# A change to a kernel

A Trainium2 kernel in raw Bass. Each change is traced through the code before it is run; then its result is given, and at the end why.

## The kernel

This version passes the check below. Parts that the changes do not touch are left out, as marked.

~~~python
from contextlib import ExitStack
import concourse.bass as bass
from concourse import mybir
import numpy as np
STAGES = (0, 1, 2, 3, 4, 5, 6, 7)
ALU = mybir.AluOpType
ACT = mybir.ActivationFunctionType
AX = mybir.AxisListType
F32 = mybir.dt.float32
F32R = mybir.dt.float32r
BF16 = mybir.dt.bfloat16
U32 = mybir.dt.uint32
P = 128
B, S, D = 4, 512, 128
TPC = S // P
NT = B * TPC
T = B * S
H8, HD8 = 16, 8
LN_EPS = 1e-5
NEG = -1.0e30
def tiles(c, n=TPC):
    return bass.ds(c * n, n)
# ... lines 23 to 28 stand in the diff
    def did(self, ins):
        self.n += 1
        ins.then_inc(self.sem, 1)
        return self.n
    def wait(self, n=None):
        self.eng.wait_ge(self.sem, self.base + (self.n if n is None else n))
    def then(self, ins):
        self.did(ins)
        self.wait()
    def end(self):
        assert self.n == self.total, (self.sem, self.n, self.total)
class Shared:
    def __init__(self, nc, ctx, weights, extra):
        self.nc, self.weights, self.extra = nc, weights, extra
        self.x = ctx.enter_context(nc.sbuf_tensor("x_resid", [P, NT, D], F32))
        self.xnT = ctx.enter_context(nc.sbuf_tensor("xnT", [P, T], F32))
        self.ident = ctx.enter_context(nc.sbuf_tensor("ident", [P, P], F32))
        self.identb = ctx.enter_context(nc.sbuf_tensor("identb", [P, P], BF16))
        self.mhalf = ctx.enter_context(nc.sbuf_tensor("mhalf", [P, NT], F32))
        self.sems, self.old_sems, self.fresh, self.stale = ExitStack(), ExitStack(), [], []
        order = list(weights.values())
# ... lines 50 to 55 stand in the diff
            self.outs = nc.dram_tensor("expert_rows", [2 * T + SLOTS7, D], F32, kind="Internal").ap()
    def sem(self, name):
        s = self.sems.enter_context(self.nc.semaphore(name))
        self.fresh.append(s)
        return s
    def stage_over(self):
        self.old_sems.close()
        self.old_sems, self.sems = self.sems, ExitStack()
        self.stale, self.fresh = self.fresh, []
    def w(self, stage):
        buf = self.wbuf[list(self.weights).index(stage) % 2]
        out, at = {}, 0
        for name, rows, n in self.weights[stage][1]:
            out[name] = buf[0:rows, at:at + n]
            at += n
        return out
    def spare(self, ctx, name, stage, n):
        order = list(self.weights)
        at = order.index(stage) + 1
# ... lines 75 to 78 left out
        return ctx.enter_context(self.nc.sbuf_tensor(name, [P, n], F32))[:, :]
    def gen(self, w):
        out, at = {}, 0
# ... lines 82 to 89 left out
    def load_next(self, eng, stage):
        for s in self.stale:
            eng.sem_clear(s)
        order = list(self.weights)
        at = order.index(stage) + 1
        if at < len(order):
            self.load_weights(eng, order[at])
class LayerNorm:
    def __init__(self, sh, ctx, tag, ps=None, src=None, keep=None, affine=None, split=False):
# ... lines 99 to 103 left out
        self.sh, self.ps, self.keep, self.affine = sh, ps, keep, affine
        self.src = sh.x if src is None else src
        sb = lambda n, shape: ctx.enter_context(nc.sbuf_tensor(f"{tag}_{n}", shape, F32))
        sem = lambda n: sh.sem(f"{tag}_{n}")
# ... lines 108 to 110 left out
        self.xn = keep if keep is not None else sb("ln_xn", [P, 2, TPC, D])
        self.s_stats, self.s_mv = sem("ln_stats_done"), sem("ln_moments_done")
        self.s_eps, self.s_rstd = sem("ln_eps_added"), sem("ln_rstd_done")
        self.s_xn, self.s_T, self.ready = sem("ln_scaled"), sem("ln_transposed"), sem("xnT_ready")
# ... lines 115 to 133 left out
    def stats_of(self, dve, c):
        nc = self.sh.nc
        for t in range(c * TPC, (c + 1) * TPC):
            nc.vector.bn_stats(self.stats[:, t, :], self.src[:, t, :]).then_inc(self.s_stats, 1)
        for t in range(c * TPC, (c + 1) * TPC):
            dve.wait_ge(self.s_stats, t + 1)
            nc.vector.bn_aggr(self.mv[:, t, :], self.stats[:, t, :]).then_inc(self.s_mv, 1)
    def scaled(self, dve, c):
        dve.wait_ge(self.s_rstd, c + 1)
        if c >= 2 and self.keep is None:
            dve.wait_ge(self.s_T, c - 1)
        for i in range(TPC):
            t = c * TPC + i
            self.sh.nc.vector.tensor_scalar(self.xn_tile(c, i), self.src[:, t, :], self.mv[:, t, 0:1],
                                            self.rstd[:, t:t + 1], ALU.subtract, ALU.mult).then_inc(self.s_xn, 1)
# ... lines 149 to 159 left out
    def rstd_of(self, pool, c):
        nc = self.sh.nc
        ts = slice(c * TPC, (c + 1) * TPC)
        pool.wait_ge(self.s_mv, (c + 1) * TPC)
        nc.gpsimd.tensor_scalar(self.rstd[:, ts], self.mv[:, ts, 1], LN_EPS, 1.0,
                                ALU.add, ALU.mult).then_inc(self.s_eps, 1)
        pool.wait_ge(self.s_eps, c + 1)
        nc.gpsimd.tensor_tensor(self.rstd[:, ts], self.rstd[:, ts], self.sh.mhalf[:, ts],
                                ALU.pow).then_inc(self.s_rstd, 1)
    def turned(self, pe, c, ps=None):
        if ps is None:
            ps = self.ps[c % 2]
            if c >= 2:
                pe.wait_ge(self.ready, c - 1)
        for i in range(TPC):
            pe.wait_ge(self.s_xn, c * TPC + i + 1)
            last = self.sh.nc.tensor.transpose(ps[:, i * P:(i + 1) * P], self.xn_tile(c, i),
                                               self.sh.ident[:, :])
        last.then_inc(self.s_T, 1)
    def copied(self, act, c, ps=None):
        nc = self.sh.nc
        act.wait_ge(self.s_T, c + 1)
        dst, ps = self.sh.xnT[:, c * S:(c + 1) * S], self.ps[c % 2][:, :] if ps is None else ps
# ... lines 183 to 203 left out
class SplitWeights:
    def __init__(self, sh, ctx, tag, pieces):
        self.nc, self.tag, self.pieces, self.parts = sh.nc, tag, pieces, []
        for n, piece in enumerate(pieces):
            self.parts.append([ctx.enter_context(sh.nc.sbuf_tensor(f"{tag}_w{n}_{m}", [P, piece.shape[1]], F32R))
# ... lines 209 to 218 left out
def ranks(nc, st, rank, s, before, gt, eq, parts=(0, 1, 2)):
# ... lines 220 to 230 left out
def make_before(nc, pool, before, e, sem):
    nc.gpsimd.memset(before[:, :, :], 1.0).then_inc(sem, 1)
    pool.wait_ge(sem, 1)
    nc.gpsimd.affine_select(out=before[:, :, :], in_=before[:, :, :], compare_op=ALU.is_gt, fill=0.0,
                            base=0, pattern=[[1, e], [-1, e]], channel_multiplier=0).then_inc(sem, 1)
# ... lines 236 to 242 left out
def gated_linear_attention(sh, stage, heads=4, dk=32, dv=64, rank=32, gate_norm=32.0, rms_eps=1e-5):
    nc, w, tag = sh.nc, sh.w(stage), f"s{stage}"
    E, W = heads * dv, P // TPC
# ... lines 246 to 249 left out
    with ExitStack() as ctx:
        sb = lambda m, shape, dt=F32: ctx.enter_context(nc.sbuf_tensor(f"{tag}_{m}", shape, dt))
        sem = lambda m: sh.sem(f"{tag}_{m}")
        bank = lambda m, n=1: ctx.enter_context(nc.psum_tensor(f"{tag}_{m}", [P, n, S], F32))
        odd = [bank(f"odd_jobs{i}")[:, 0, :] for i in range(2)]
        ps_a, ps_o = bank("pair_products", heads), bank("o", 2)
        ln = LayerNorm(sh, ctx, tag, [ps_o[:, 0, :], ps_o[:, 1, :]])
        qT, kT, b = sb("qT", [P, 2, S]), sb("kT", [P, 2, S]), sb("decay_sums", [P, 2, S])
        gk, z, soft, g = sb("gk", [rank, S]), sb("z", [P, S]), sb("softplus", [P, S]), sb("log_decay", [P, S])
        v, gate = sb("v", [P, 2, TPC, E]), sb("gate", [P, 2, TPC, E])
# ... lines 260 to 268 left out
        tri = sb("tri", [P, P])
# ... lines 270 to 275 left out
        turn = sb("wait_carrier", [P, 1])
        masks = sb("masks", [P, len(low) + 1, W])
        s_const, s_mask = sem("constants_made"), sem("mask_steps")
# ... lines 279 to 290 left out
        s_y, s_x = sem("y_ready"), sem("x_updated")
# ... lines 292 to 322 left out
        part = lambda k: slice(k * TPC * heads // 2, (k + 1) * TPC * heads // 2)
# ... lines 324 to 335 left out
        block = ctx.enter_context(nc.Block())
        @block.sync
        def _(sp):
            sh.load_next(sp, stage)
            for c in range(B):
                if c < 2:
                    sp.wait_ge(s_cleared, c + 1)
                sp.wait_ge(s_qk, 2 * c + 1)
                for h in range(heads):
                    rows = slice(h * dk, (h + 1) * dk)
                    sp.dma_start(qx[rows, c % 2, h, :], qT[rows, c % 2, :]).then_inc(s_qx[c % 2], 16)
# ... lines 347 to 704 left out
        def _(dve):
# ... lines 706 to 908 left out
                else:
                    mean_square_half(0)
                    mean_square_half(1)
            gated_half(0)
# ... lines 913 to 923 stand in the diff
    n = TPC * groups
    assert g == 4
    by_group = lambda a: a.rearrange("p t (h k) -> p (t h) k", h=groups)
    region = lambda k, m: small[:, k, 0:TPC * m].rearrange("p (t m) -> p t m", t=TPC)
    s4 = by_group(s).rearrange("p n (a b) -> p n a b", a=2)
    pmax, psum = (small[:, k, 0:2 * n].rearrange("p (n a) -> p n a", a=2) for k in (0, 1))
    best, pair, grank, allowed = (small[:, k, 0:n] for k in (2, 3, 4, 5))
    masked, rank, total = region(0, e), region(1, e), region(2, 1)
# ... lines 932 to 942 left out
    if part == 2:
        wide = allowed.unsqueeze(2).broadcast_to([P, n, g])
        st.then(nc.vector.tensor_tensor(by_group(masked), by_group(s), wide, ALU.mult))
        st.then(nc.vector.scalar_tensor_tensor(out=by_group(masked), in0=wide, scalar=-1.0, in1=by_group(masked),
                                               op0=ALU.add, op1=ALU.add))
    if part in (2, 3, 4):
        ranks(nc, st, rank, masked, before[:, :, :], gt[:, :, :, :], eq[:, :, :, :], (part - 2,))
    if part == 5:
        st.then(nc.vector.scalar_tensor_tensor(out=masked, in0=rank, scalar=top - 0.5, in1=s,
                                               op0=ALU.is_lt, op1=ALU.mult))
        st.then(nc.vector.tensor_reduce(total, masked, AX.X, ALU.add))
# ... lines 954 to 960 stand in the diff
    n_shared = f_shared // P
    route_steps = sum(part_steps)
    n_parts = len(part_steps)
    units = n_exp * f_exp // P + n_shared
    total = B * units
    K, LAG, DEEP = 3 * n_exp, 3, 4
    with ExitStack() as ctx:
        sb = lambda n, shape, dt=F32: ctx.enter_context(nc.sbuf_tensor(f"{tag}_{n}", shape, dt))
        sem = lambda n: sh.sem(f"{tag}_{n}")
        bank = lambda n, shape=(P, S), dt=F32: ctx.enter_context(nc.psum_tensor(f"{tag}_{n}", list(shape), dt))
# ... lines 971 to 974 left out
        ps_route = bank("route")
        ps_combT = ps_route[:, 256:512].bitcast(BF16)
        ln = LayerNorm(sh, ctx, tag, [ps_comb[0], ps_yT], split=True)
# ... lines 978 to 981 left out
        silu = sb("silu", [P, 2, S])
        gated = sb("gated", [P, 2, S])
        hidden = sb("hidden", [P, DEEP, S])
        hid_hi, hid_lo = (sb(f"hidden_{m}", [P, DEEP, S], F32R) for m in ("hi", "lo"))
        yT = sb("yT_in_sbuf", [P, S])
        comb = sb("comb", [P, TPC, n_exp])
# ... lines 988 to 992 left out
        small = sb("small", [P, 6, TPC * n_exp])
        pick = sb("pick", [P, n_exp], BF16)
        sel = sb("sel", [P, units - n_shared, P], BF16)
        before = sb("before", [P, n_exp, n_exp], BF16)
        gt = sb("gt", [P, TPC, n_exp, n_exp], BF16)
        eq = sb("eq", [P, TPC, n_exp, n_exp], BF16)
        s_pick, s_sel, s_before, s_zero = sem("pick_made"), sem("sel_made"), sem("before_made"), sem("parts_cleared")
        s_logits, s_scores = sem("logits_ready"), sem("scores_ready")
        s_route = sem("route_steps")
        s_partsT, s_combT = sem("parts_transposed"), sem("combT_ready")
        s_up, s_silu = sem("gate_up_ready"), sem("silu_ready")
# ... lines 1004 to 1009 stand in the diff
        def gated_before(n):
            c, u = divmod(n, units)
            return c * (units - n_shared) + max(u - n_shared, 0)
# ... lines 1013 to 1018 stand in the diff
            for part in range(3):
                pool.wait_ge(s_pick, part + 1)
                nc.gpsimd.affine_select(out=pick[:, :], in_=pick[:, :], compare_op=ALU.not_equal, fill=1.0,
                                        base=-part * n_exp, pattern=[[-1, n_exp]],
                                        channel_multiplier=1).then_inc(s_pick, 1)
# ... lines 1024 to 1028 left out
            split.gpsimd(pool, range(2, 3))
            ln.rstd_of(pool, 3)
            split.gpsimd(pool, range(3, 6))
            for n in range(total):
# ... lines 1033 to 1038 stand in the diff
        @block.tensor
        def _(pe):
            pe.wait_ge(sh.wsem[stage], 16)
            def logits(first, n):
                pe.wait_ge(ln.ready, first + n)
                out = ps_logits(first, n)
                for t in range(n * TPC):
                    at = (first * TPC + t) * P
                    last = nc.tensor.matmul(out[:, t, :], sh.xnT[:, at:at + P], w["router"], start=True, stop=True)
                last.then_inc(s_logits, 1)
            def gate_up(n):
# ... lines 1050 to 1161 left out
        def _(dve):
# ... lines 1163 to 1186 left out
            dve.wait_ge(s_before, 2)
# ... lines 1188 to 1192 left out
            for n in range(total):
                c, u = divmod(n, units)
                dve.wait_ge(s_silu, n + 1)
                if n >= DEEP:
                    dve.wait_ge(s_lo, n - DEEP + 1)
                if u < n_shared:
                    nc.vector.tensor_tensor(hidden[:, n % DEEP, :], silu[:, n % 2, :], ps_up[n % 2][:, :],
                                            ALU.mult).then_inc(s_hidden, 1)
                else:
                    nc.vector.tensor_tensor(gated[:, n % 2, :], silu[:, n % 2, :], ps_up[n % 2][:, :],
                                            ALU.mult).then_inc(s_gated, 1)
                    dve.wait_ge(s_gated, gated_before(n) + 1)
                    nc.vector.tensor_tensor(hidden[:, n % DEEP, :], gated[:, n % 2, :], ps_comb[n % 2][:, :],
                                            ALU.mult).then_inc(s_hidden, 1)
# ... lines 1207 to 1210 left out
                        dve.wait_ge(s_scores, 2)
                    dve.wait_ge(s_partsT, c + 1)
                    route_part(c + 1, u - 1)
# ... lines 1214 to 1219 stand in the diff
    with ExitStack() as ctx:
        sb = lambda m, shape, dt=F32: ctx.enter_context(nc.sbuf_tensor(f"{tag}_{m}", shape, dt))
        sem = lambda m: sh.sem(f"{tag}_{m}")
        bank = lambda m, shape=(P, S): ctx.enter_context(nc.psum_tensor(f"{tag}_{m}", list(shape), F32))
        ps_a = [bank(f"a{i}") for i in range(2)]
        ps_b = [bank(f"b{i}") for i in range(2)]
        ps_y = [bank(f"y{i}", (P, TPC, D)) for i in range(2)]
        ps_t = [bank(f"t{i}") for i in range(2)]
        ln = LayerNorm(sh, ctx, tag, ps_t, split=True)
        wt = [w[name].rearrange("p (k o) -> p k o", k=n) for name in ("h1", "h2")]
        split = SplitWeights(sh, ctx, tag, [w["w1"], w["w2"]] + [m[:, k, :] for m in wt for k in range(n)])
        silu = sb("silu", [P, 2, S])
# ... lines 1232 to 1236 left out
        s_up, s_silu, s_h0 = sem("gate_up_ready"), sem("silu_ready"), sem("h0_ready")
# ... lines 1238 to 1240 left out
        s_y, s_x = sem("y_summed"), sem("x_updated")
        clear = 7 in sh.weights
        if clear:
            empty = sb("empty_slots", [P, SLOTS7 // P, D + 1])
            empty_i = sb("empty_int", [P, SLOTS7 // P], mybir.dt.int32)
        s_empty = sem("empty_slots_made")
        block = ctx.enter_context(nc.Block())
        @block.sync
        def _(sp):
            sh.load_next(sp, stage)
            if clear:
                sp.wait_ge(s_empty, 3)
                sp.dma_start(sh.disp[0:SLOTS7].rearrange("(p r) d -> p r d", p=P), empty[:, :, :]).then_inc(
                    sh.slots_cleared, 16)
                sp.dma_start(sh.outs[0:2 * T].rearrange("(p r) d -> p r d", p=P), empty[:, :, 0:D]).then_inc(
                    sh.slots_cleared, 16)
                sp.wait_ge(sh.slots_cleared, 32)
# ... lines 1258 to 1420 left out
        for name, lag, part in TEMPLATE:
# ... lines 1422 to 1431 left out
def causal_attention(sh, stage, ctx, ln, probs, p1, p2, po, pm, wst, qk_bias, s_wst, wv, wo, v_bias, o_bias, scale,
                     before_scalar, before_vector, before_tensor, norm_gpsimd, after_norm_gpsimd, hs=None, extra=None, later_scalar=None, out_ready=None):
    nc, tag = sh.nc, f"s{stage}"
    SLOTS = 3
    sb = lambda m, shape, dt=F32: ctx.enter_context(nc.sbuf_tensor(f"{tag}_{m}", shape, dt))
    sem = lambda m: sh.sem(f"{tag}_{m}")
# ... lines 1438 to 1445 left out
    wide = sb("max_wide", [P, 2, TPC, 4, 32])
# ... lines 1447 to 1456 left out
    s_oq, s_turn = sem("o_quad_in_sbuf"), sem("o_quad_transposed")
    s_rec, s_norm = sem("recip_done"), sem("o_normalised")
    s_oT, s_oTs, s_y, s_x = sem("o_transposed"), sem("oT_in_sbuf"), sem("y_ready"), sem("x_updated")
# ... lines 1460 to 1463 left out
    block = ctx.enter_context(nc.Block())
# ... lines 1465 to 1470 left out
    def _(sp):
        if extra:
            sp.dma_start(extra[0], extra[1]).then_inc(extra[2], 16)
        sh.load_next(sp, stage)
# ... lines 1475 to 1480 left out
        nc.gpsimd.affine_select(out=mask[:, S - P:], in_=mask[:, S - P:], compare_op=ALU.is_ge, fill=NEG,
                                base=0, pattern=[[-1, P]], channel_multiplier=1).then_inc(s_mask, 1)
# ... lines 1483 to 1587 left out
        def turn(q):
            pe.wait_ge(s_oq, q + 1)
            for i in range(TPC):
                last = nc.tensor.transpose(po[:, i * P:(i + 1) * P], oq[:, i * P:(i + 1) * P], sh.ident[:, :])
            last.then_inc(s_turn, 1)
# ... lines 1593 to 1664 left out
        st = Steps(dve, s_setup, 0, SETUP)
# ... lines 1666 to 1745 left out
def low_rank_attention(sh, stage):
    nc, w, tag = sh.nc, sh.w(stage), f"s{stage}"
    R = 64
    with ExitStack() as ctx:
        bank = lambda m, shape=(P, S): ctx.enter_context(nc.psum_tensor(f"{tag}_{m}", list(shape), F32))
# ... lines 1751 to 1756 left out
        ln = LayerNorm(sh, ctx, tag, p1, split=True)
# ... lines 1758 to 1791 left out
        flat = [[part[:, k, :, :, :].rearrange("p h r d -> p (h r d)") for part in wst] for k in range(2)]
# ... lines 1793 to 1799 left out
    width = sum(n for _, n in L2_SEGMENTS)
    with ExitStack() as ctx:
        bank = lambda m, shape=(P, S): ctx.enter_context(nc.psum_tensor(f"{tag}_{m}", list(shape), F32))
        sem = lambda m: sh.sem(f"{tag}_{m}")
# ... lines 1804 to 1811 left out
        ln = LayerNorm(sh, ctx, tag, p1, src=sh.hs, affine=(w["ln1_g"], w["ln1_b"]), split=True)
# ... lines 1813 to 1816 left out
        flat = probs[:, :, :, :].rearrange("p a x n -> p (a x n)")
# ... lines 1818 to 1821 left out
        first = sum(m for _, m in L2_SEGMENTS[:2])
# ... lines 1823 to 1894 left out
def generated_mlp(sh, stage, hid=512):
# ... lines 1896 to 1899 left out
        sb = lambda m, shape, dt=F32: ctx.enter_context(nc.sbuf_tensor(f"{tag}_{m}", shape, dt))
        sem = lambda m: sh.sem(f"{tag}_{m}")
        bank = lambda m, shape=(P, S): ctx.enter_context(nc.psum_tensor(f"{tag}_{m}", list(shape), F32))
        ps_h = [bank(f"h{i}") for i in range(4)]
        ps_y = [bank(f"y{i}", (P, TPC, D)) for i in range(2)]
        ps_t = [bank(f"t{i}") for i in range(2)]
        ln = LayerNorm(sh, ctx, tag, ps_t, src=sh.hs, affine=(w["ln2_g"], w["ln2_b"]))
        h = sb("h", [P, 4, S])
        s_h, s_gelu, s_y, s_x, s_bias = (sem("h_summed"), sem("h_ready"), sem("y_summed"), sem("x_updated"),
                                         sem("bias_added"))
        block = ctx.enter_context(nc.Block())
        @block.gpsimd
        def _(pool):
            for c in range(B):
                ln.rstd_of(pool, c)
            for c in range(B):
                pool.wait_ge(ln.s_xn, (c + 1) * TPC)
                ts = slice(c * TPC, (c + 1) * TPC)
                nc.gpsimd.tensor_tensor(sh.x[:, ts, :], sh.x[:, ts, :],
                                        gen["cm_b"].unsqueeze(1).broadcast_to([P, TPC, D]), ALU.add).then_inc(s_bias, 1)
# ... lines 1920 to 1968 left out
        sh.hs = ctx.enter_context(nc.sbuf_tensor("hs", [P, NT, D], F32))
# ... lines 1970 to 1982 left out
        first = [("v", 0, u) for u in range(2, 2 * TPC)] if g == 0 else []
# ... lines 1984 to 1995 left out
def full_attention(sh, stage, heads=16, dh=64):
# ... lines 1997 to 2060 left out
        def _(sp):
            sh.load_next(sp, stage)
# ... lines 2063 to 2312 left out
def dispatched_ffn(sh, stage, n_exp=8, hid=512, top=2):
# ... lines 2314 to 2316 left out
    U = top * NT
# ... lines 2318 to 2320 left out
    with ExitStack() as ctx:
# ... lines 2322 to 2328 left out
        ROW = D + 1
# ... lines 2330 to 2470 left out
            def turn(e):
                pe.wait_ge(s_rows[e % 3], 16 * (e // 3 + 1))
                if e >= 2:
                    pe.wait_ge(s_rowsT, e - 1)
                for i in range(n_slot):
                    last = nc.tensor.transpose(ps_t[e % 2][:, i * P:(i + 1) * P], rows[:, e % 3, i, 0:D], sh.ident[:, :])
                last.then_inc(s_turn, 1)
# ... lines 2478 to 2563 left out
            def give_slots(c):
                ts = slice(c * TPC, (c + 1) * TPC)
                dve.wait_ge(s_count, c + 1)
                within = ps_count[c % 2][:, 0:TPC * K16].rearrange("p (t k e) -> p t k e", t=TPC, k=top)
                st.then(nc.vector.tensor_tensor(slot_of[:, ts, :, :], within, every(run[:, :, :], TPC), ALU.add))
                st.did(nc.vector.tensor_tensor(run[:, :, :], run[:, :, :], ps_count[c % 2][:, TPC * K16:(TPC + 1) * K16].rearrange(
                    "p (k e) -> p k e", k=top), ALU.add))
                keep(ts, 0).then_inc(s_idx, 1)
# ... lines 2572 to 2640 left out
def program(nc, x_in, weights, extra, out):
    with ExitStack() as ctx:
        sh = Shared(nc, ctx, weights, extra)
        sem = lambda n: ctx.enter_context(nc.semaphore(n))
        s_x, s_zero, s_id, s_half, s_out = (sem("x_loaded"), sem("ident_cleared"), sem("ident_made"),
                                            sem("mhalf_made"), sem("x_stored"))
        with nc.Block() as block:
            @block.sync
            def _(sp):
                for c in range(B):
                    sp.dma_start(sh.x[:, c * TPC:(c + 1) * TPC, :],
                                 x_in[c].rearrange("(t p) d -> p t d", p=P)).then_inc(s_x, 16)
                sh.load_weights(sp, list(weights)[0])
                sp.wait_ge(s_x, 16 * B)
            @block.gpsimd
            def _(pool):
                nc.gpsimd.memset(sh.mhalf[:, :], -0.5).then_inc(s_half, 1)
                for n, m in enumerate((sh.ident, sh.identb)):
                    nc.gpsimd.memset(m[:, :], 0.0).then_inc(s_zero, 1)
                    pool.wait_ge(s_zero, n + 1)
                    nc.gpsimd.affine_select(out=m[:, :], in_=m[:, :], compare_op=ALU.not_equal, fill=1.0,
                                            base=0, pattern=[[-1, P]], channel_multiplier=1).then_inc(s_id, 1)
# ... lines 2663 to 2665 left out
        with nc.Block() as block:
            @block.sync
            def _(sp):
                for c in range(B):
                    sp.dma_start(out[c].rearrange("(t p) d -> p t d", p=P),
                                 sh.x[:, c * TPC:(c + 1) * TPC, :]).then_inc(s_out, 16)
                sp.wait_ge(s_out, 16 * B)
        sh.old_sems.close()
# ... lines 2674 to 2680 stand in the diff
    6: full_attention,
    7: dispatched_ffn,
}
def _t(a):
    import numpy as np
    return np.moveaxis(a, -1, 0).reshape(a.shape[-1], -1)
def _fold(a):
    k = a.shape[0] // P
    return a.reshape(k, P, -1).transpose(1, 0, 2).reshape(P, -1)
# ... lines 2690 to 2699 left out
def _layout(stage, a):
    import numpy as np
    cat = lambda *parts: np.concatenate(parts, axis=1)
# ... lines 2703 to 2706 left out
    if stage == 1:
        down = cat(_fold(_t(a["w2_s"])), _fold(a["w2_e"].transpose(0, 2, 1).reshape(-1, D)))
        return [("router", _t(a["w_gate"])), ("gate", cat(_t(a["w1_s"]), _t(a["w1_e"]))),
                ("up", cat(_t(a["w3_s"]), _t(a["w3_e"]))), ("down", down)]
    if stage == 2:
        factor = np.concatenate([a["q_a"].transpose(2, 0, 1).reshape(64, -1), a["k_a"].transpose(2, 0, 1).reshape(64, -1)])
        other = np.concatenate([a["q_b"].transpose(1, 0, 2).reshape(64, -1), a["k_b"].transpose(1, 0, 2).reshape(64, -1)])
# ... lines 2714 to 2722 stand in the diff
            return cat(_t(a["ca_" + p + "_w"]), _stacked(ca_b[:2 * D]), _rows(ca_b[2 * D:]),
                       _t(a["cp_" + p + "_w"]), _rows(a["cp_" + p + "_b"]), _t(a["cf_" + p + "_w"]), _col(cf_b),
                       _fold(_t(a["cm_" + p + "_w"])), _rows(a["cm_" + p + "_b"]))
# ... lines 2726 to 2749 left out
def kernel(**inputs):
# ... lines 2751 to 2755 left out
    x_in = nc.dram_tensor("x_in", [B, S, D], F32, kind="ExternalInput").ap()
# ... lines 2757 to 2776 left out
~~~

## The check

Each version is built for the chip and then run in the instruction-level simulator with its race detector on. The run must end, and the outputs must be finite and agree with the reference within bounds. A version can fail by a data race, a semaphore race, a deadlock, NaN or inf, wrong values, a read of memory that it has not written, or a refusal by the build. The simulator fills memory that was never written with NaN and refuses most reads of bytes that still belong to an earlier tile. The race detector takes semaphore waits and drains, with what follows from them, as order. Queue order serves between TensorE's matmuls and transposes, except in the row-tile case below; on another engine it does not order a compute instruction's write after an earlier compute instruction's read, whatever the distance. It also counts as data races, when nothing orders them, two engines on one PSUM bank and 32-partition quadrant, reads included; two matmuls from different row tiles of one tiling mode into one bank and quadrant; and two Pool instructions in which different Q7 cores both read or both write the same 16 partitions, the cores being counted from each operand's start partition. A wait on an engine's compute instruction covers its earlier compute instructions. Most reads of SBUF or PSUM bytes last written under another tensor's name are refused, padding included.

## Change 1, to the kernel above

~~~diff
--- before.py
+++ after.py
@@ -23,6 +23,10 @@
 def cols(c, n=S):
     return bass.ds(c * n, n)
 SLOTS7 = 2 * T
+SORT_TILES = T // P + 7
+SORT_ROWS = 8 * T + 1024
+SORT_CLEARS = 9
+NO_TOKEN = 1.0e6
 class Steps:
     def __init__(self, eng, sem, base, total):
         self.eng, self.sem, self.base, self.total, self.n = eng, sem, base, total, 0
@@ -50,6 +54,12 @@
         width = [max([w.shape[1] for w, _ in order[i::2]] or [1]) for i in range(2)]
         self.wbuf = [ctx.enter_context(nc.sbuf_tensor(f"wbuf{i}", [P, width[i]], F32)) for i in range(2)]
         self.wsem = {s: ctx.enter_context(nc.semaphore(f"weights_loaded_{s}")) for s in weights}
+        if 3 in weights:
+            self.fields_cleared = ctx.enter_context(nc.semaphore("fields_cleared"))
+            self.sorted_put = ctx.enter_context(nc.semaphore("sorted_rows_put"))
+            self.sorted_stored = ctx.enter_context(nc.semaphore("sorted_y_stored"))
+            self.by_expert = nc.dram_tensor("rows_by_expert", [SORT_ROWS, D + 1], F32, kind="Internal").ap()
+            self.by_token = nc.dram_tensor("rows_by_token", [T + SORT_TILES * P, D], F32, kind="Internal").ap()
         if 7 in weights:
             self.slots_cleared = ctx.enter_context(nc.semaphore("slots_cleared"))
             self.disp = nc.dram_tensor("dispatched", [SLOTS7 + 2 * T, D + 1], F32, kind="Internal").ap()
@@ -913,11 +923,6 @@
             gated_half(1)
             residual_half(0)
             residual_half(1)
-def route_top1(nc, st, part, s, comb, before, gt, eq, small):
-    rank = small[:, 0, :].rearrange("p (t e) -> p t e", t=TPC)
-    ranks(nc, st, rank, s, before[:, :, :], gt[:, :, :, :], eq[:, :, :, :], (part,))
-    if part == 3:
-        st.then(nc.vector.tensor_scalar(comb, rank, 0.5, None, ALU.is_lt))
 def route_groups(nc, st, part, s, comb, before, gt, eq, small, groups=4, top_groups=2, top=4):
     e = s.shape[2]
     g = e // groups
@@ -954,7 +959,6 @@
         st.then(nc.vector.tensor_scalar(total, total, 1e-6, None, ALU.add))
         st.then(nc.vector.reciprocal(total, total))
         st.then(nc.vector.tensor_tensor(comb, masked, total.broadcast_to([P, TPC, e]), ALU.mult))
-ROUTE_TOP1_STEPS = (1, 2, 2, 1, 5)
 ROUTE_GROUPS_STEPS = (5, 6, 3, 2, 2, 5, 5)
 def routed_ffn(sh, stage, n_exp, f_exp, f_shared, score_func, route, part_steps):
     nc, w, tag = sh.nc, sh.w(stage), f"s{stage}"
@@ -1004,6 +1008,10 @@
         s_gated, s_hidden = sem("gated_done"), sem("hidden_ready")
         s_hi, s_lo = sem("hidden_hi_ready"), sem("hidden_lo_ready")
         s_down, s_yT, s_turned, s_x = sem("down_done"), sem("yT_copied"), sem("y_turned"), sem("x_updated")
+        clear = 3 in sh.weights
+        if clear:
+            empty = sb("empty_rows", [P, NT, D + 1])
+        s_empty = sem("empty_rows_made")
         block = ctx.enter_context(nc.Block())
         def ps_logits(c, n):
             return ps_route[:, c * TPC * n_exp:(c + n) * TPC * n_exp].rearrange("p (t e) -> p t e", e=n_exp)
@@ -1013,6 +1021,13 @@
         @block.sync
         def _(sp):
             sh.load_next(sp, stage)
+            if clear:
+                sp.wait_ge(s_empty, 2)
+                for at in range(0, SORT_ROWS, T):
+                    n = min(T, SORT_ROWS - at) // P
+                    sp.dma_start(sh.by_expert[at:at + n * P].rearrange("(p r) d -> p r d", p=P),
+                                 empty[:, 0:n, :]).then_inc(sh.fields_cleared, 16)
+                sp.wait_ge(sh.fields_cleared, 16 * SORT_CLEARS)
         @block.gpsimd
         def _(pool):
             nc.gpsimd.memset(pick[:, :], 0.0).then_inc(s_pick, 1)
@@ -1033,6 +1048,9 @@
                 if n % UPP == 0 and n < units - 2 * UPP:
                     block_no = n // UPP + 2
                     split.gpsimd(pool, range(3 * block_no, 3 * block_no + 3))
+                if n == units and clear:
+                    nc.gpsimd.memset(empty[:, :, 0:D], 0.0).then_inc(s_empty, 1)
+                    nc.gpsimd.memset(empty[:, :, D], NO_TOKEN).then_inc(s_empty, 1)
                 pool.wait_ge(s_hi, n + 1)
                 nc.gpsimd.tensor_tensor(hid_lo[:, n % DEEP, :], hidden[:, n % DEEP, :],
                                         hid_hi[:, n % DEEP, :].bitcast(F32), ALU.subtract).then_inc(s_lo, 1)
@@ -1214,6 +1232,355 @@
                 if u == LAG + 1 and c >= 1:
                     update(c - 1)
             update(B - 1)
+def sorted_ffn(sh, stage, n_exp=8, f_exp=256, f_shared=256):
+    nc, w, tag = sh.nc, sh.w(stage), f"s{stage}"
+    n_f, n_sh = f_exp // P, f_shared // P
+    assert n_f == 2 and n_sh == 2
+    J, WIDE, RING = SORT_TILES, 3 * f_exp, 6
+    n_each = n_exp * TPC
+    with ExitStack() as ctx:
+        sb = lambda m, shape, dt=F32: ctx.enter_context(nc.sbuf_tensor(f"{tag}_{m}", shape, dt))
+        sem = lambda m: sh.sem(f"{tag}_{m}")
+        bank = lambda m: ctx.enter_context(nc.psum_tensor(f"{tag}_ps_{m}", [P, S], F32))
+        ps_t = [bank(f"turned{i}") for i in range(2)]
+        ps_gu = [bank(f"gate_up{i}") for i in range(2)]
+        ps_h = [bank(f"hidden{i}") for i in range(2)]
+        ps_route, ps_y = bank("route"), bank("y")
+        ps_out = [ps_route, ps_y]
+        xn = sb("xn", [P, NT, D + 1])
+        ln = LayerNorm(sh, ctx, tag, ps_t, keep=xn[:, :, 0:D])
+        ones, tri = sb("ones", [P, P], BF16), sb("tri", [P, P], BF16)
+        before = sb("before", [P, n_exp, n_exp])
+        AT_RUN, AT_LIMIT = n_exp, 2 * n_exp
+        AT_J = AT_LIMIT + n_exp * NT
+        AT_ROW = AT_J + J
+        AT_SPARE = AT_ROW + J
+        AT_TOKEN = AT_SPARE + J
+        numbers_i = sb("numbers_int", [P, AT_TOKEN + NT], mybir.dt.int32)
+        numbers = sb("numbers", [P, AT_TOKEN])
+        top, best = sb("top", [P, TPC]), sb("best", [P, TPC])
+        val = sb("val", [P, TPC, n_exp])
+        chosen = sb("chosen", [P, NT, n_exp], BF16)
+        slot_of, picked = sb("slot_of", [P, TPC, n_exp]), sb("picked", [P, TPC, n_exp])
+        where, idx = sb("where", [P, NT]), sb("idx", [P, NT], U32)
+        filled, n_tiles = sb("filled", [P, n_exp, NT]), sb("n_tiles", [P, n_exp])
+        ahead, first = sb("ahead", [P, n_exp, n_exp]), sb("first_tile", [P, n_exp])
+        step = sb("row_step", [P, n_exp])
+        past, moved = sb("past", [P, J, n_exp - 1]), sb("moved", [P, J, n_exp - 1])
+        table, table_i = sb("table", [P, 2, J]), sb("table_int", [P, 2, J], mybir.dt.int32)
+        silu_s, hid_s = sb("shared_silu", [P, n_sh, S]), sb("shared_hidden", [P, 2, n_sh, S])
+        rows, rowsT = sb("rows", [P, RING, D + 1]), sb("rowsT", [P, 3, P])
+        place_i = sb("place_int", [P, J], U32)
+        silu_e, hid_e = sb("silu", [P, 2, f_exp]), sb("hidden", [P, 2, f_exp])
+        hidT = sb("hiddenT", [P, 2, f_exp])
+        y = sb("y", [P, J, D])
+        back = sb("back", [P, NT, D])
+        run = numbers[:, AT_RUN:AT_LIMIT]
+        s_const, s_before, s_int, s_number = sem("constants_made"), sem("before_made"), sem("numbers_made"), sem("numbers_ready")
+        s_route = sem("route_steps")
+        s_logits, s_chosen, s_count = sem("logits_ready"), sem("choices_ready"), sem("counts_ready")
+        s_idx, s_table, s_put = sem("idx_ready"), sem("table_ready"), sh.sorted_put
+        s_up, s_silu, s_hid = sem("shared_gate_up_ready"), sem("shared_silu_ready"), sem("shared_hidden_ready")
+        s_sdown, s_x = sem("shared_down_done"), sem("x_updated")
+        s_rows = [sem(f"rows_loaded{i}") for i in range(RING)]
+        s_turn, s_rowsT, s_gu = sem("rows_transposed"), sem("rowsT_ready"), sem("gate_up_ready")
+        s_esilu, s_hide, s_hturn, s_hidT = sem("silu_ready"), sem("hidden_ready"), sem("hidden_transposed"), sem("hiddenT_ready")
+        s_down, s_y, s_placed, s_out = sem("down_done"), sem("y_ready"), sem("places_ready"), sh.sorted_stored
+        s_back = [sem(f"rows_back{c}") for c in range(B)]
+        block = ctx.enter_context(nc.Block())
+        def ps_logits(c):
+            return ps_t[c % 2][:, 0:n_each].rearrange("p (t e) -> p t e", t=TPC)
+        def ps_count(c):
+            return (ps_y, ps_route)[c % 2][:, 0:n_each + n_exp]
+        @block.sync
+        def _(sp):
+            sh.load_next(sp, stage)
+            sp.wait_ge(s_table, 1)
+            _, at = nc.values_load_multi_w_load_instructions(
+                table_i[0:1, 1, :], engines=[mybir.EngineType.SP], min_val=0, max_val=SORT_ROWS - P,
+                skip_runtime_bounds_check_because="the rows are counted from tiles of tokens, at most so many")
+            sp.wait_ge(s_put, 16 * NT)
+            for j in range(J):
+                if j >= RING:
+                    sp.wait_ge(s_turn, j - RING + 1)
+                    sp.wait_ge(s_placed, j - RING + 1)
+                sp.dma_start(rows[:, j % RING, :], sh.by_expert[bass.ds(at[j], P), :]).then_inc(s_rows[j % RING], 16)
+            sp.wait_ge(s_out, 16 * J)
+            for c in range(B):
+                sp.dma_start(back[:, tiles(c), :], sh.by_token[c * S:(c + 1) * S].rearrange(
+                    "(t p) d -> p t d", p=P)).then_inc(s_back[c], 16)
+        @block.gpsimd
+        def _(pool):
+            part = lambda at, n: numbers_i[:, at:at + n]
+            nc.gpsimd.iota(part(0, n_exp), pattern=[[-1, n_exp]], base=n_exp, channel_multiplier=0).then_inc(s_int, 1)
+            nc.gpsimd.iota(part(AT_RUN, n_exp), pattern=[[T, n_exp]], base=0, channel_multiplier=0).then_inc(s_int, 1)
+            nc.gpsimd.iota(part(AT_TOKEN, NT), pattern=[[P, NT]], base=0, channel_multiplier=1).then_inc(s_int, 1)
+            ln.rstd_of(pool, 0)
+            nc.gpsimd.iota(part(AT_LIMIT, n_exp * NT), pattern=[[T, n_exp], [P, NT]], base=0,
+                           channel_multiplier=0).then_inc(s_int, 1)
+            nc.gpsimd.iota(part(AT_J, J), pattern=[[1, J]], base=0, channel_multiplier=0).then_inc(s_int, 1)
+            nc.gpsimd.iota(part(AT_ROW, J), pattern=[[P, J]], base=0, channel_multiplier=0).then_inc(s_int, 1)
+            nc.gpsimd.iota(part(AT_SPARE, J), pattern=[[P, J]], base=T, channel_multiplier=1).then_inc(s_int, 1)
+            nc.gpsimd.memset(ones[:, :], 1.0).then_inc(s_const, 1)
+            nc.gpsimd.memset(tri[:, :], 1.0).then_inc(s_const, 1)
+            ln.rstd_of(pool, 1)
+            pool.wait_ge(s_const, 2)
+            nc.gpsimd.affine_select(out=tri[:, :], in_=tri[:, :], compare_op=ALU.is_gt, fill=0.0, base=0,
+                                    pattern=[[1, P]], channel_multiplier=-1).then_inc(s_const, 1)
+            ln.rstd_of(pool, 2)
+            make_before(nc, pool, before, n_exp, s_before)
+            ln.rstd_of(pool, 3)
+            pool.wait_ge(sh.fields_cleared, 16 * SORT_CLEARS)
+            for c in range(B):
+                pool.wait_ge(s_idx, c + 1)
+                for t in range(c * TPC, (c + 1) * TPC):
+                    nc.gpsimd.indirect_dma_start(sh.by_expert, bass.IndirectOffsetOnAxis(ap=idx[:, t:t + 1], axis=0),
+                                                 xn[:, t, :], None).then_inc(s_put, 16)
+            for j in range(J):
+                pool.wait_ge(s_placed, j + 1)
+                pool.wait_ge(s_y, j + 1)
+                nc.gpsimd.indirect_dma_start(sh.by_token, bass.IndirectOffsetOnAxis(ap=place_i[:, j:j + 1], axis=0),
+                                             y[:, j, :], None).then_inc(s_out, 16)
+        @block.tensor
+        def _(pe):
+            pe.wait_ge(sh.wsem[stage], 16)
+            def logits(c):
+                pe.wait_ge(ln.ready, c + 1)
+                for i in range(TPC):
+                    at = (c * TPC + i) * P
+                    last = nc.tensor.matmul(ps_logits(c)[:, i, :], sh.xnT[:, at:at + P], w["router"], start=True, stop=True)
+                last.then_inc(s_logits, 1)
+            def count(c):
+                pe.wait_ge(s_chosen, c + 1)
+                if c == 0:
+                    pe.wait_ge(s_const, 3)
+                if c >= 2:
+                    pe.wait_ge(s_idx, c - 1)
+                ps, n = ps_count(c), n_each
+                flat = chosen[:, tiles(c), :].rearrange("p t e -> p (t e)")
+                nc.tensor.matmul(ps[:, 0:n], tri[:, :], flat, start=True, stop=False, skip_group_check=True)
+                for i in range(1, TPC):
+                    nc.tensor.matmul(ps[:, i * n_exp:n], ones[:, :], flat[:, 0:n - i * n_exp], start=False,
+                                     stop=(i == TPC - 1), skip_group_check=True)
+                for i in range(TPC):
+                    last = nc.tensor.matmul(ps[:, n:n + n_exp], ones[:, :], flat[:, i * n_exp:(i + 1) * n_exp],
+                                            start=(i == 0), stop=(i == TPC - 1), skip_group_check=True)
+                last.then_inc(s_count, 1)
+            def shared_up(c, f):
+                pe.wait_ge(ln.ready, c + 1)
+                if c:
+                    pe.wait_ge(s_hid, (c - 1) * n_sh + f + 1)
+                for m, ps in zip(("gate", "up"), (ps_gu, ps_h)[f]):
+                    last = nc.tensor.matmul(ps[:, :], w[m][:, f * P:(f + 1) * P], sh.xnT[:, cols(c)], start=True, stop=True)
+                last.then_inc(s_up, 1)
+            def shared_down(c):
+                pe.wait_ge(s_hid, (c + 1) * n_sh)
+                pe.wait_ge(*((s_x, c) if c else (s_idx, B - 1)))
+                for i in range(TPC):
+                    for f in range(n_sh):
+                        last = nc.tensor.matmul(ps_y[:, i * P:(i + 1) * P], hid_s[:, c % 2, f, i * P:(i + 1) * P],
+                                                w["down"][:, f * P:(f + 1) * P], start=(f == 0 and i == 0),
+                                                stop=(f == n_sh - 1), skip_group_check=True)
+                last.then_inc(s_sdown, 1)
+            for c in range(2):
+                ln.turned(pe, c)
+                logits(c)
+            count(0)
+            shared_up(0, 0)
+            pe.wait_ge(s_chosen, 1)
+            ln.turned(pe, 2)
+            logits(2)
+            count(1)
+            shared_up(0, 1)
+            pe.wait_ge(s_chosen, 2)
+            ln.turned(pe, 3)
+            logits(3)
+            count(2)
+            shared_up(1, 0)
+            count(3)
+            shared_down(0)
+            shared_up(1, 1)
+            shared_down(1)
+            for c in range(2, B):
+                for f in range(n_sh):
+                    shared_up(c, f)
+                shared_down(c)
+            pe.wait_ge(s_table, 1)
+            _, at = nc.values_load_multi_w_load_instructions(
+                table_i[0:1, 0, :], engines=[mybir.EngineType.PE], min_val=0, max_val=(n_exp - 1) * WIDE,
+                skip_runtime_bounds_check_because="each is the number of experts that lie before, times their width")
+            def turn(j):
+                pe.wait_ge(s_rows[j % RING], 16 * (j // RING + 1))
+                pe.wait_ge(*((s_rowsT, j - 1) if j >= 2 else (s_chosen, B)))
+                nc.tensor.transpose(ps_t[j % 2][:, 0:P], rows[:, j % RING, 0:D], sh.ident[:, :]).then_inc(s_turn, 1)
+            def gate_up(j):
+                pe.wait_ge(s_rowsT, j + 1)
+                pe.wait_ge(*((s_hide, j - 1) if j >= 2 else (s_hid, B * n_sh)))
+                nc.tensor.matmul(ps_gu[j % 2][:, :], rowsT[:, j % 3, :], w["experts"][:, bass.ds(at[j], 2 * f_exp)],
+                                 start=True, stop=True).then_inc(s_gu, 1)
+            def turn_hidden(j):
+                pe.wait_ge(s_hide, j + 1)
+                if j >= 2:
+                    pe.wait_ge(s_hidT, j - 1)
+                for f in range(n_f):
+                    last = nc.tensor.transpose(ps_h[j % 2][:, f * P:(f + 1) * P], hid_e[:, j % 2, f * P:(f + 1) * P],
+                                               sh.ident[:, :])
+                last.then_inc(s_hturn, 1)
+            def down(j):
+                pe.wait_ge(s_hidT, j + 1)
+                if j >= 2:
+                    pe.wait_ge(s_y, j - 1)
+                else:
+                    pe.wait_ge(*((s_idx, B), (s_x, B))[j])
+                for f in range(n_f):
+                    w_f = w["experts"][:, 2 * f_exp + f * P:]
+                    last = nc.tensor.matmul(ps_out[j % 2][:, 0:D], hidT[:, j % 2, f * P:(f + 1) * P],
+                                            w_f[:, bass.ds(at[j], D)], start=(f == 0), stop=(f == n_f - 1))
+                last.then_inc(s_down, 1)
+            turn(0)
+            turn(1)
+            for j in range(J + 2):
+                if j < J:
+                    gate_up(j)
+                if j + 2 < J:
+                    turn(j + 2)
+                if j >= 2:
+                    down(j - 2)
+                if 1 <= j <= J:
+                    turn_hidden(j - 1)
+        @block.scalar
+        def _(act):
+            def shared_silu(c, f):
+                act.wait_ge(s_up, c * n_sh + f + 1)
+                nc.scalar.activation(silu_s[:, f, :], (ps_gu, ps_h)[f][0][:, :], ACT.Silu).then_inc(s_silu, 1)
+            def take_rows(j):
+                act.wait_ge(s_turn, j + 1)
+                if j >= 3:
+                    act.wait_ge(s_gu, j - 2)
+                nc.scalar.copy(rowsT[:, j % 3, :], ps_t[j % 2][:, 0:P]).then_inc(s_rowsT, 1)
+            ln.copied(act, 0)
+            ln.copied(act, 1)
+            shared_silu(0, 0)
+            ln.copied(act, 2)
+            shared_silu(0, 1)
+            ln.copied(act, 3)
+            for c in range(1, B):
+                for f in range(n_sh):
+                    shared_silu(c, f)
+            take_rows(0)
+            take_rows(1)
+            for j in range(J + 2):
+                if j < J:
+                    act.wait_ge(s_gu, j + 1)
+                    nc.scalar.activation(silu_e[:, j % 2, :], ps_gu[j % 2][:, 0:f_exp], ACT.Silu).then_inc(s_esilu, 1)
+                if j + 2 < J:
+                    take_rows(j + 2)
+                if j >= 2:
+                    act.wait_ge(s_down, j - 1)
+                    nc.scalar.copy(y[:, j - 2, :], ps_out[j % 2][:, 0:D]).then_inc(s_y, 1)
+        @block.vector
+        def _(dve):
+            st = Steps(dve, s_route, 0, B * 7 + 10)
+            wide = lambda a: a.unsqueeze(2).broadcast_to([P, a.shape[1], n_exp])
+            every = lambda a, n: a.unsqueeze(1).broadcast_to([P, n] + list(a.shape[1:]))
+            desc, limit = numbers[:, 0:n_exp], numbers[:, AT_LIMIT:AT_J].rearrange("p (e t) -> p e t", e=n_exp)
+            of_j, row_j, spare = numbers[:, AT_J:AT_ROW], numbers[:, AT_ROW:AT_SPARE], numbers[:, AT_SPARE:]
+            def choose(c):
+                dve.wait_ge(s_logits, c + 1)
+                st.then(nc.vector.tensor_reduce(top[:, :], ps_logits(c), AX.X, ALU.max))
+                st.then(nc.vector.tensor_tensor(val[:, :, :], ps_logits(c), wide(top[:, :]), ALU.is_equal))
+                st.then(nc.vector.tensor_tensor(val[:, :, :], val[:, :, :], every(desc, TPC), ALU.mult))
+                st.then(nc.vector.tensor_reduce(best[:, :], val[:, :, :], AX.X, ALU.max))
+                nc.vector.tensor_tensor(chosen[:, tiles(c), :], val[:, :, :], wide(best[:, :]),
+                                        ALU.is_equal).then_inc(s_chosen, 1)
+            def give_slots(c):
+                dve.wait_ge(s_count, c + 1)
+                within = ps_count(c)[:, 0:n_each].rearrange("p (t e) -> p t e", t=TPC)
+                st.then(nc.vector.tensor_tensor(slot_of[:, :, :], within, every(run, TPC), ALU.add))
+                st.did(nc.vector.tensor_tensor(picked[:, :, :], slot_of[:, :, :], chosen[:, tiles(c), :], ALU.mult))
+                nc.vector.tensor_tensor(run, run, ps_count(c)[:, n_each:], ALU.add).then_inc(s_number, 1)
+                st.wait()
+                st.then(nc.vector.tensor_reduce(where[:, tiles(c)], picked[:, :, :], AX.X, ALU.add))
+                nc.vector.tensor_copy(idx[:, tiles(c)], where[:, tiles(c)]).then_inc(s_idx, 1)
+                dve.wait_ge(s_number, 3 + c)
+            def tables():
+                st.then(nc.vector.tensor_tensor(filled[:, :, :], run.unsqueeze(2).broadcast_to([P, n_exp, NT]), limit,
+                                                ALU.is_gt))
+                st.then(nc.vector.tensor_reduce(n_tiles[:, :], filled[:, :, :], AX.X, ALU.add))
+                dve.wait_ge(s_before, 2)
+                st.then(nc.vector.tensor_tensor(ahead[:, :, :], every(n_tiles[:, :], n_exp), before[:, :, :], ALU.mult))
+                st.did(nc.vector.tensor_scalar(step[:, :], n_tiles[:, :], float(-P), float(T), ALU.mult, ALU.add))
+                st.then(nc.vector.tensor_reduce(first[:, :], ahead[:, :, :], AX.X, ALU.add))
+                st.then(nc.vector.tensor_tensor(past[:, :, :], every(first[:, 1:], J),
+                                                of_j.unsqueeze(2).broadcast_to([P, J, n_exp - 1]), ALU.is_le))
+                st.did(nc.vector.tensor_tensor(moved[:, :, :], past[:, :, :], every(step[:, 0:n_exp - 1], J), ALU.mult))
+                st.then(nc.vector.tensor_reduce(table[:, 0, :], past[:, :, :], AX.X, ALU.add))
+                st.did(nc.vector.tensor_scalar(table[:, 0, :], table[:, 0, :], float(WIDE), None, ALU.mult))
+                st.then(nc.vector.tensor_reduce(table[:, 1, :], moved[:, :, :], AX.X, ALU.add))
+                st.end()
+                nc.vector.tensor_tensor(table[:, 1, :], table[:, 1, :], row_j, ALU.add).then_inc(s_number, 1)
+                dve.wait_ge(s_number, 3 + B)
+                nc.vector.tensor_copy(table_i[:, :, :], table[:, :, :]).then_inc(s_table, 1)
+            def shared_hidden(c, f):
+                dve.wait_ge(s_silu, c * n_sh + f + 1)
+                if c >= 2:
+                    dve.wait_ge(s_sdown, c - 1)
+                nc.vector.tensor_tensor(hid_s[:, c % 2, f, :], silu_s[:, f, :], (ps_gu, ps_h)[f][1][:, :],
+                                        ALU.mult).then_inc(s_hid, 1)
+            def add_shared(c):
+                dve.wait_ge(s_sdown, c + 1)
+                nc.vector.tensor_tensor(sh.x[:, tiles(c), :], sh.x[:, tiles(c), :],
+                                        ps_y[:, :].rearrange("p (t d) -> p t d", t=TPC), ALU.add).then_inc(s_x, 1)
+            ln.stats_of(dve, 0)
+            ln.stats_of(dve, 1)
+            ln.scaled(dve, 0)
+            ln.stats_of(dve, 2)
+            ln.scaled(dve, 1)
+            ln.stats_of(dve, 3)
+            dve.wait_ge(s_int, 7)
+            nc.vector.tensor_copy(numbers[:, :], numbers_i[:, 0:AT_TOKEN]).then_inc(s_number, 1)
+            nc.vector.tensor_copy(xn[:, :, D], numbers_i[:, AT_TOKEN:]).then_inc(s_number, 1)
+            dve.wait_ge(s_number, 2)
+            choose(0)
+            ln.scaled(dve, 2)
+            give_slots(0)
+            choose(1)
+            shared_hidden(0, 0)
+            ln.scaled(dve, 3)
+            give_slots(1)
+            choose(2)
+            shared_hidden(0, 1)
+            give_slots(2)
+            choose(3)
+            give_slots(3)
+            tables()
+            for f in range(n_sh):
+                shared_hidden(1, f)
+            add_shared(0)
+            add_shared(1)
+            for c in range(2, B):
+                for f in range(n_sh):
+                    shared_hidden(c, f)
+                add_shared(c)
+            for j in range(J + 1):
+                if j < J:
+                    dve.wait_ge(s_rows[j % RING], 16 * (j // RING + 1))
+                    nc.vector.tensor_tensor(place_i[:, j:j + 1], rows[:, j % RING, D:D + 1], spare[:, j:j + 1],
+                                            ALU.min).then_inc(s_placed, 1)
+                    dve.wait_ge(s_esilu, j + 1)
+                    if j >= 2:
+                        dve.wait_ge(s_hturn, j - 1)
+                    nc.vector.tensor_tensor(hid_e[:, j % 2, :], silu_e[:, j % 2, :], ps_gu[j % 2][:, f_exp:],
+                                            ALU.mult).then_inc(s_hide, 1)
+                if j >= 1:
+                    dve.wait_ge(s_hturn, j)
+                    if j >= 3:
+                        dve.wait_ge(s_down, j - 2)
+                    nc.vector.tensor_copy(hidT[:, (j - 1) % 2, :], ps_h[(j - 1) % 2][:, 0:f_exp]).then_inc(s_hidT, 1)
+            for c in range(B):
+                dve.wait_ge(s_back[c], 16)
+                nc.vector.tensor_tensor(sh.x[:, tiles(c), :], sh.x[:, tiles(c), :], back[:, tiles(c), :],
+                                        ALU.add).then_inc(s_x, 1)
 def ternary_ffn(sh, stage, hid=512):
     nc, w, tag = sh.nc, sh.w(stage), f"s{stage}"
     n = hid // P
@@ -2674,7 +3041,7 @@
 RUN = {
     0: gated_linear_attention,
     1: lambda sh, s: routed_ffn(sh, s, 16, 64, 128, ACT.Sigmoid, route_groups, ROUTE_GROUPS_STEPS),
-    3: lambda sh, s: routed_ffn(sh, s, 8, 256, 256, ACT.Copy, route_top1, ROUTE_TOP1_STEPS),
+    3: sorted_ffn,
     2: low_rank_attention,
     4: generated_block,
     5: ternary_ffn,
@@ -2714,9 +3081,9 @@
         return [("a", factor), ("b", other), ("v", _t(a["v_w"])), ("o", _t(a["o_w"])), ("v_b", _rows(a["v_b"])),
                 ("o_b", _rows(a["o_b"]))]
     if stage == 3:
-        down = cat(_fold(_t(a["w_down_s"])), _fold(a["down"].transpose(0, 2, 1).reshape(-1, D)))
-        return [("router", _t(a["router"])), ("gate", cat(_t(a["w_gate_s"]), _t(a["gate"]))),
-                ("up", cat(_t(a["w_up_s"]), _t(a["up"]))), ("down", down)]
+        experts = [part for e in range(8) for part in (_t(a["gate"][e]), _t(a["up"][e]), _fold(_t(a["down"][e])))]
+        return [("router", _t(a["router"])), ("gate", _t(a["w_gate_s"])), ("up", _t(a["w_up_s"])),
+                ("down", _fold(_t(a["w_down_s"]))), ("experts", cat(*experts))]
     if stage == 4:
         def column(p):
             ca_b, cf_b = a["ca_" + p + "_b"], a["cf_" + p + "_b"]
~~~

### Trace

1. The hunks, in order.
 - Constants: `SORT_TILES` = 16+7 = 23, `SORT_ROWS` = 16384+1024 = 17408, `SORT_CLEARS` = 9, `NO_TOKEN` = 1e6.
 - `Shared`: three long-lived semaphores, DRAM `by_expert` [17408,129] and `by_token` [2048+2944=4992,128].
 - `route_top1` and `ROUTE_TOP1_STEPS` go.
 - `routed_ffn`: `empty` [P,16,129], `s_empty`, two Pool memsets at n == units, nine SP clearing DMAs.
 - `sorted_ffn`: new stage 3 with eight PSUM banks, an SBUF ring of six rows, two indirect-DMA phases and register loads on SP and PE.
 - `RUN[3]` and the stage 3 layout.

2. Clearing. `range(0, SORT_ROWS, T)` gives 0, 2048, ..., 16384: nine trips. The last has n = 1024//128 = 8, covering rows 16384..17407. SP waits for 16*9 = 144. Both memsets precede the DMAs through `sp.wait_ge(s_empty, 2)`. Stage 1 has units = 16*64/128+1 = 9 and total = 36, so n == 9 occurs. `fields_cleared` is not in `fresh`, so `load_next` never clears it, and Pool's 144 wait in stage 3 holds. `empty` adds 8256 bytes; the remaining stage 1 sizes are partly left out, so no total can be formed.

3. Layout. The weight width was 8+2304*3 = 6920 columns; it is now 8+3*256+8*768 = 6920, so `wbuf` does not grow. An expert has gate 0..255, up 256..511 and folded down 512..767. `down` reads `w_f` from 512+128f at `at[j]`; the largest is 5376+640+128 = 6144, the exact end. `gate_up` ends at 5888.

4. Numbers. Offsets are 8, 16, 144, 167, 190, 213; `numbers_i` has 229 columns. There are seven iotas (3+4), matching `dve.wait_ge(s_int, 7)`. Is there a cycle with LayerNorm? `rstd_of(0)` and `rstd_of(1)` need only s_mv 4 and 8, and both come from DVE before that wait. The last four iotas follow `rstd_of(0)`, so it closes.

5. Routing arithmetic. `desc` is 8..1, so ties pick the lowest expert. `tri[p,m]` is kept for m-p > 0, an exclusive prefix. The shifted `ones` matmuls add earlier tiles. The second group's start clears the bank's written bits, but the first group has already finished; data remains and is only read. `run` starts at 2048e and ends at 2048e+count. `filled` counts ceil(count/128). `before[a,b]` is 1 for b<a, so `first` is a prefix of tiles. `past` sums to the expert number. Row = 128j + sum(2048-128*n_tiles) = 2048e+128(j-first[e]).

6. Do trailing tiles leave the tensor? The worst case is all tokens on expert 7: 14336+128*22 = 17152, plus 128 = 17280, below 17408. At most (2048+8*127)/128 = 23 whole tiles are needed. Unused rows carry 1e6, and `ALU.min` sends them to spare T+128j+p, at most 4991. Every index in one scatter is distinct, which the Trainium skill's DMA rule on repeated destination indices requires. Every token row 0..2047 is written once before being read back.

7. Step counts. `choose` does 4 and `give_slots` 3: 7 per chunk. `tables` does filled, n_tiles, ahead, step, first, past, moved, reduce, scale, reduce = 10, so `end()` holds. `s_number`: 2 copies, then waits 3, 4, 5, 6 for `run`, then 7 for the table. Is `moved` (only `did`) ready for its reduce? The `then` after it waits for the following count and covers it. The rewrite of `val` in the next `choose` follows waits in `give_slots` that cover the `chosen` instruction.

8. PSUM in the first phase. `ps_t[c%2]` goes transpose, ACT copy, logits, DVE read. `turned(2)` has `pe.wait_ge(s_chosen, 1)` and `turned(3)` waits for 2. `logits` waits for `ready`. `count(2)` on `ps_y` waits s_idx 1 and `count(3)` on `ps_route` waits s_idx 2. `shared_down(0)` waits s_idx 4 before taking `ps_y`; later ones wait for s_x. Its single start at i=0, f=0 clears the bits; each later f=0 region then overwrites and f=1 adds.

9. First-phase cycle? PE: turned 0/1, count(0), shared_up(0,0), turned(2) needs s_xn 12, which DVE supplies before `give_slots(0)`. count(1) needs choose(1), which follows give_slots(0), which needs count(0). turned(3) needs `scaled(3)`, placed before give_slots(1). ACT's silu(0,0) needs s_up 1, issued before turned(2). shared_down(1) needs s_hid 4 and s_x 1; DVE does both shared_hidden(1,f) and add_shared(0) first. `silu_s` reuse is protected by shared_up's s_hid wait, passed on through s_up. No cycle.

10. Put and fetch. `idx` follows the token column copy and `scaled` on DVE, so Pool's s_idx wait covers all of `xn[:, t, :]`. SP waits for all 16*16 = 256 of `s_put`, so overlapping increments cannot satisfy it early. Ring reload j=6 waits s_turn 1 and s_placed 1, the two readers of slot 0. Each slot has its own semaphore, so j=22 (slot 4) waits at 64 = 16*(22//6+1).

11. Expert loop, j=0: turn(0) needs s_chosen 4, freeing both `ps_t`. gate_up(0) needs s_hid 8, freeing `ps_gu`, and with it `ps_h`. j=5: gate_up waits s_hide 4 (tile 3); ACT reads columns 0..255, then DVE waits s_esilu 6 before reading 256..511 of that bank, so the two engines never share it at once. down(3) waits s_hidT 4 and s_y 2; turn_hidden(4) waits s_hide 5 and s_hidT 3. `hid_e` waits s_hturn 4, and `hidT` for tile 4 waits s_down 3. `rowsT[j%3]` waits s_gu j-2. down(0) waits s_idx 4 for `ps_route`, down(1) s_x 4 for `ps_y`.

12. Last trips: at j=23 PE does down(21), turn_hidden(22); at 24 down(22). DVE's j=23 waits s_hturn 23; ACT ends with y 22. Pool's 23 scatters give 368 = the s_out wait before the `back` loads, each with its own semaphore. Nothing waits on a missing increment.

13. Legality. Eight banks exactly. Each DVE instruction has at most one PSUM tensor input; Pool has none. Stationary operands are 128 wide, outputs at most 512 columns. Twenty-three registers each on SP and PE are loaded; the Trainium skill does not state a register limit, so that is a residual build risk. `xn_tile` for a `keep` view stands in left-out lines.

14. Weighing. No fault was found. The riskiest access is the runtime-addressed read of `by_expert`, closed by `sp.wait_ge(s_put, 16 * NT)` and the row bound of step 6. Register pressure, stage 1 space and left-out LayerNorm lines remain. The forecast is a pass.

Verdict before the run: it passes the check (chance of passing: 80 in 100).

### Result

The version passed the check. It also gave the right result on a Trainium2 chip.

## Why change 1 passed

A near version failed with a data race:

~~~text
RaceCondition: Single-core race (core 0)
WRITE(rows_by_token) without proper synchronization with prior op WRITE(rows_by_token) that updates s3_y_stored to 48, but this WRITE only waited on s3_y_stored >= 0 since its last clear or decrement (16 increments before that are not counted). Both are SDMA packets (numbered per (queue, engine) ring, over the whole run, in the order their producers registered them): prior is packet #18 on SWDGE queue 0 (qPoolDynamic) engine 2; current is packet #21 on SWDGE queue 0 (qPoolDynamic) engine 2: same ring (engine 2), but no packet from #18 up to (not including) #21 carries DMB or WB, and a bit on t [cut]
[cut]
~~~

From that version to this one (the hunks that bear on the fault; 4 others are left out):

~~~diff
--- before.py
+++ after.py
@@ -27,4 +27,5 @@
 SORT_ROWS = 8 * T + 1024
 SORT_CLEARS = 9
+NO_TOKEN = 1.0e6
 class Steps:
     def __init__(self, eng, sem, base, total):
@@ -56,6 +57,8 @@
         if 3 in weights:
             self.fields_cleared = ctx.enter_context(nc.semaphore("fields_cleared"))
+            self.sorted_put = ctx.enter_context(nc.semaphore("sorted_rows_put"))
+            self.sorted_stored = ctx.enter_context(nc.semaphore("sorted_y_stored"))
             self.by_expert = nc.dram_tensor("rows_by_expert", [SORT_ROWS, D + 1], F32, kind="Internal").ap()
-            self.by_token = nc.dram_tensor("rows_by_token", [2 * T, D], F32, kind="Internal").ap()
+            self.by_token = nc.dram_tensor("rows_by_token", [T + SORT_TILES * P, D], F32, kind="Internal").ap()
         if 7 in weights:
             self.slots_cleared = ctx.enter_context(nc.semaphore("slots_cleared"))
@@ -1048,8 +1050,6 @@
                     split.gpsimd(pool, range(3 * block_no, 3 * block_no + 3))
                 if n == units and clear:
-                    nc.gpsimd.iota(empty_i[:, :], pattern=[[1, NT]], base=T, channel_multiplier=NT).then_inc(s_empty, 1)
                     nc.gpsimd.memset(empty[:, :, 0:D], 0.0).then_inc(s_empty, 1)
-                    pool.wait_ge(s_empty, 2)
-                    nc.gpsimd.tensor_copy(empty[:, :, D], empty_i[:, :]).then_inc(s_empty, 1)
+                    nc.gpsimd.memset(empty[:, :, D], NO_TOKEN).then_inc(s_empty, 1)
                 pool.wait_ge(s_hi, n + 1)
                 nc.gpsimd.tensor_tensor(hid_lo[:, n % DEEP, :], hidden[:, n % DEEP, :],
@@ -1255,5 +1255,6 @@
         AT_J = AT_LIMIT + n_exp * NT
         AT_ROW = AT_J + J
-        AT_TOKEN = AT_ROW + J
+        AT_SPARE = AT_ROW + J
+        AT_TOKEN = AT_SPARE + J
         numbers_i = sb("numbers_int", [P, AT_TOKEN + NT], mybir.dt.int32)
         numbers = sb("numbers", [P, AT_TOKEN])
@@ -1320,4 +1321,5 @@
             nc.gpsimd.iota(part(AT_J, J), pattern=[[1, J]], base=0, channel_multiplier=0).then_inc(s_int, 1)
             nc.gpsimd.iota(part(AT_ROW, J), pattern=[[P, J]], base=0, channel_multiplier=0).then_inc(s_int, 1)
+            nc.gpsimd.iota(part(AT_SPARE, J), pattern=[[P, J]], base=T, channel_multiplier=1).then_inc(s_int, 1)
             nc.gpsimd.memset(ones[:, :], 1.0).then_inc(s_const, 1)
             nc.gpsimd.memset(tri[:, :], 1.0).then_inc(s_const, 1)
@@ -1483,5 +1485,5 @@
             every = lambda a, n: a.unsqueeze(1).broadcast_to([P, n] + list(a.shape[1:]))
             desc, limit = numbers[:, 0:n_exp], numbers[:, AT_LIMIT:AT_J].rearrange("p (e t) -> p e t", e=n_exp)
-            of_j, row_j = numbers[:, AT_J:AT_ROW], numbers[:, AT_ROW:AT_TOKEN]
+            of_j, row_j, spare = numbers[:, AT_J:AT_ROW], numbers[:, AT_ROW:AT_SPARE], numbers[:, AT_SPARE:]
             def choose(c):
                 dve.wait_ge(s_logits, c + 1)
@@ -1536,5 +1538,5 @@
             ln.scaled(dve, 1)
             ln.stats_of(dve, 3)
-            dve.wait_ge(s_int, 6)
+            dve.wait_ge(s_int, 7)
             nc.vector.tensor_copy(numbers[:, :], numbers_i[:, 0:AT_TOKEN]).then_inc(s_number, 1)
             nc.vector.tensor_copy(xn[:, :, D], numbers_i[:, AT_TOKEN:]).then_inc(s_number, 1)
@@ -1564,5 +1566,6 @@
                 if j < J:
                     dve.wait_ge(s_rows[j % RING], 16 * (j // RING + 1))
-                    nc.vector.tensor_copy(place_i[:, j:j + 1], rows[:, j % RING, D:D + 1]).then_inc(s_placed, 1)
+                    nc.vector.tensor_tensor(place_i[:, j:j + 1], rows[:, j % RING, D:D + 1], spare[:, j:j + 1],
+                                            ALU.min).then_inc(s_placed, 1)
                     dve.wait_ge(s_esilu, j + 1)
                     if j >= 2:
~~~

The easiest place to break is the unused rows of a tile. Every scatter writes 128 rows of `by_token`, and Pool issues the 23 scatters with no wait on `s_out` between them. Only disjoint destinations keep them apart.

Real rows carry tokens 0 to 2047, each put once. An unused row carries `NO_TOKEN`, and `ALU.min` with `spare[:, j:j + 1]` turns it into T + 128j + p, unique over tiles and partitions. The last is 4991, inside the 4992 rows. A real token is always below its spare, so the min leaves it alone.

The near version filled the token column by an iota with `base=T` and `channel_multiplier=NT`, and one `empty` buffer served all nine clearing DMAs. Row r of `by_expert` below 16384 therefore held T + (r mod 2048); the last DMA, with n = 8, gave row 16384 + 8p + i the value T + 16p + i, from the same range. Unused rows at the same offset in two experts' regions named one `by_token` row, and two unordered scatters wrote it. The message fits this, though it names no row: WRITE against WRITE on `rows_by_token`, the prior one raising `s3_y_stored` to 48 (likely tile 2), the current one having waited for 0.

The deciding rule is the message's, and the Trainium skill's DMA page agrees: two DMAs through one engine that write the same bytes are not ordered by sharing it; the page names the completion semaphore as the ordering a kernel author has. The collided rows lie at T or above and `back` reads only 0 to T-1, so harm on a chip is unlikely (not run).

The trace in hindsight. Step 6 decided it: it derives T+128j+p, bounds it by 4991 and finds each token row written once. It states distinctness only within "one scatter"; that different scatters are also disjoint follows from the 128j term but was not said, though it is exactly what the near version lacked. Step 14 ranked the `by_expert` read as riskiest instead. Step 8 misreads one wait: `shared_down(0)` waits for `s_idx` at B - 1 = 3, not 4. Three is enough, because `ps_y` holds the counts of chunks 0 and 2, and `give_slots(2)`, its last reader, raises `s_idx` to 3; chunk 3 uses `ps_route`. No other false step was found. The pass settles for this build the doubts on 23 registers each for SP and PE, on stage 1 space for `empty`, and on `xn_tile` with a `keep` view, which rested on left-out lines.

To carry over. When padded rows of several unordered scatter DMAs go to dummy destinations, check that the dummy rows differ between scatters as well as within each one, even if nobody reads them.
